# A change to a kernel

A Trainium2 kernel in raw Bass. Each change is traced through the code before it is run; then its result is given, and at the end why.

## The inputs

The reference program's inputs, by name, type and shape:

~~~text
x: float32 [6250, 256]
src: int32 [100000]
dst: int32 [100000]
L0_gnn_W: float32 [512, 256]
L0_gnn_b: float32 [256]
L0_mix_t: float32 [4]
L0_mix_w_qkv: float32 [256, 384]
L0_mix_mem_kv: float32 [2, 4, 32, 4]
L0_mix_w_out: float32 [128, 256]
L0_mix_b_out: float32 [256]
L0_mix_g_out: float32 [256]
L0_mix_g_pre: float32 [256]
L0_ffn_Wr: float32 [256, 8]
L0_ffn_br: float32 [8]
L0_ffn_ln_g: float32 [8, 256]
L0_ffn_ln_b: float32 [8, 256]
L0_ffn_W1: float32 [8, 256, 1024]
L0_ffn_b1: float32 [8, 1024]
L0_ffn_W2: float32 [8, 1024, 256]
L0_ffn_b2: float32 [8, 256]
~~~

## The kernel

This version passes the check below. Parts that the changes do not touch are left out, as marked.

~~~python
from contextlib import ExitStack
import concourse.bass as bass
from concourse import mybir
F32 = mybir.dt.float32
BF16 = mybir.dt.bfloat16
F32R = mybir.dt.float32r
I32 = mybir.dt.int32
U32 = mybir.dt.uint32
ALU = mybir.AluOpType
ACT = mybir.ActivationFunctionType
AX = mybir.AxisListType.X
ds = bass.ds
P = 128
# ... lines 14 to 30 left out
RT = 6
FIRST, SECOND = 3, 4
GROUP_AT = [0, FIRST] + list(range(FIRST + SECOND, NT, RT))
GROUP_LEN = [FIRST, SECOND] + [RT] * (len(GROUP_AT) - 2)
# ... lines 35 to 41 left out
EXPERTS, HIDDEN = 8, 1024
# ... lines 43 to 46 left out
PAYW = 266
W_AT, ID_AT = D, D + EXPERTS
# ... lines 49 to 58 left out
    def after(self, ins):
        self.count = self.count + 1
        ins.then_inc(self.sem, 1)
        self.eng.wait_ge(self.sem, self.count)
# ... lines 63 to 83 left out
def build_program(nc, x, src, dst, gnn_W, gnn_b, w_qkv, mem_kv, w_out, b_out, g_out, g_pre,
                  Wr, br, ln_g, ln_b, W1, b1, W2, b2, out):
    ctx = ExitStack()
    with ctx:
# ... lines 88 to 148 left out
        acc, acc_r = shared("acc", [P, NT + 1, PAYW])
        acc_flat = acc[:, :, :].rearrange("p t w -> p (t w)")
# ... lines 151 to 153 left out
        S, S_r = shared("S", [P, 2, S_GROUP, P])
# ... lines 155 to 174 left out
        before = sb("before", [P, P], BF16)
# ... lines 176 to 184 left out
        cnt = sb("cnt", [P, EXPERTS], BF16)
# ... lines 186 to 238 left out
        eoff = tiny(EXPERTS)
# ... lines 240 to 287 left out
        mv, ixf, posf = tiny3(RT, 2), tiny3(RT, 2), tiny3(RT, 2)
        posi = [tiny3(RT, 2).bitcast(I32) for _ in range(2)]
# ... lines 290 to 292 left out
        oh1, oh2, wv, wt, rk, pp = (small4[:, k * RT * EXPERTS:(k + 1) * RT * EXPERTS].rearrange("p (t e) -> p t e", e=EXPERTS)
                                    for k in range(6))
        picked = sb("picked", [P, RT, EXPERTS], BF16)
        dcnt = sb("dcnt", [P, EXPERTS])
        bank = [ctx.enter_context(nc.psum_tensor(f"bank{i}", [P, 512], F32)) for i in range(8)]
        x_bank, z_bank = bank[0:LN_BUFS], bank[LN_BUFS:2 * LN_BUFS]
        names = """consts_pool consts_dve kv_weights_in kv_weights acc_zeroed weights_in neigh_in dve_links act_links sort_links edges_written edges_in
# ... lines 300 to 309 left out
            lg_mm pick_ready e2_ready rank_mm pay_ready
# ... lines 311 to 360 left out
        def pad_rows(eng, e):
            r = eng.value_load(padpos_i[0:1, e:e + 1], min_val=0, max_val=PADROW - MT)
            eng.dma_start(bucket_d[ds(r, MT), :].rearrange("(j p) w -> p j w", p=P),
                          padrow.rearrange("p (o w) -> p o w", o=1).to_broadcast([P, 2, PAYW])).then_inc(s["pads_out"], 16)
# ... lines 365 to 368 left out
        def _(sp):
            def load_x(n):
                t0, nt = tiles_of(n)
                until(sp, x_in[n % X_AHEAD], 16 * (n // X_AHEAD))
                if n < LN_UNITS - 1:
                    sp.dma_start(x_all[:, t0:t0 + nt, :], x_t[:, t0:t0 + nt, :]).then_inc(x_in[n % X_AHEAD], 16)
# ... lines 375 to 388 left out
                sp.dma_start(edges_d[EFULL + 1:EROWS, k, :], epad[0:1, k * D:k * D + nr * P].rearrange("p (r e) -> p r e", e=P)).then_inc(w, 16)
            for n in range(8, LN_UNITS):
                load_x(n)
            def store_z(n):
                t0, nt = tiles_of(n)
                z_taken(sp, n)
                sp.dma_start(z_t[:, t0:t0 + nt, :], zs[n % LN_BUFS][:, 0:nt, :]).then_inc(z_out[n % LN_BUFS], 16)
            for n in range(8):
                store_z(n)
            sp.wait_ge(s["ecol_ready"], 1)
            sp.dma_start(step_d.rearrange("(p j) -> p j", j=STEPS_J), dcol).then_inc(s["step_rows_out"], 16)
            for n in range(8, 10):
                store_z(n)
            sp.wait_ge(s["step_rows_out"], 16)
            sp.wait_ge(w, 16 * 8)
            sp.dma_start(drow_flat, step_d.rearrange("(o n) -> o n", o=1)).then_inc(s["drow_in"], 16)
            for n in range(10, LN_UNITS):
                store_z(n)
            for t in range(NT):
                sp.wait_ge(s["xa_ready"], t + 1)
                sp.dma_start(xnT_d[t], xTs[:, :]).then_inc(s["xa_out"], 16)
            def load_s(t):
                n = P if t < NT - 1 else TAIL
                sp.dma_start(sB[0:n, :], x[t * P:t * P + n, :]).then_inc(s["sb_in"], 16)
            sp.wait_ge(s["kv_mm"], NT)
            sp.wait_ge(s["xa_out"], 16 * NT)
            sp.dma_start(xTs[:, :], xnT_d[0]).then_inc(s["xb_in"], 16)
            load_s(0)
            def store_b(t):
                sp.wait_ge(s["bu_ready"], t + 1)
                sp.dma_start(bu_d[ds(t, 1), :, 0:D].rearrange("o p d -> (o p) d"), b_s).then_inc(s["bu_out"], 16)
            def io_b(t, first=False, last=False):
                if not last:
                    sp.wait_ge(s["qu_mm"], t + 1)
                    sp.dma_start(xTs[:, :], xnT_d[ds(t + 1, 1)].rearrange("o p d -> (o p) d")).then_inc(s["xb_in"], 16)
                sp.wait_ge(s["qu_evac"], t + 1)
                sp.dma_start(bu_d[ds(t, 1), :, D:2 * D].rearrange("o p d -> (o p) d"), u_s).then_inc(s["u_out"], 16)
                if not first:
                    store_b(t - 1)
                    load_s(t)
            def io_load(t, to, frm):
                io_b(t)
                sp.dma_start(to, frm).then_inc(s["w1_in"], 16)
            def w1_of(e):
                return (w1s[:, ds(e * (DC * HIDDEN), DC * HIDDEN)].rearrange("p (c n) -> p c n", c=DC),
                        W1[ds(e, 1)].rearrange("o (c p) n -> p (o c) n", p=P))
            def store_split(e, q, n):
                sp.wait_ge(s["w2_split"], n + 1)
                for to, frm in ((w2hi_d, w2hi), (w2lo_d, w2lo)):
                    sp.dma_start(to[ds(e, 1), :, q * QW:(q + 1) * QW].rearrange("o p n -> (o p) n"), frm).then_inc(s["w2_out"], 16)
            def io_split(t, q):
                io_b(t)
                n = t - SPLIT_AT
                e = n - q * EXPERTS
                if e > 0:
                    store_split(e - 1, q, n - 1)
                elif q > 0:
                    store_split(EXPERTS - 1, q - 1, n - 1)
                sp.dma_start(w2raw.rearrange("p (c n) -> p c n", n=D),
                             w2_parts[ds(e, 1), q].rearrange("o p c n -> p (o c) n")).then_inc(s["w2raw_in"], 16)
            io_b(0, first=True)
            sp.wait_ge(s["M2_ready"], 1)
            for t in range(1, SPLIT_AT):
                io_load(t, *w1_of(t - 1))
            for t in range(SPLIT_AT, SPLIT_END):
                io_split(t, (t - SPLIT_AT) // EXPERTS)
            io_b(SPLIT_END)
            store_split(EXPERTS - 1, SPLITS - 1, EXPERTS * SPLITS - 1)
            sp.wait_ge(s["w2_out"], 32 * EXPERTS * SPLITS)
            def load_ub(g):
                u, b = (v[:, 0:GROUP_LEN[g], :] for v in ub_of[g])
                t0, nt = GROUP_AT[g], GROUP_LEN[g]
                sp.dma_start(u, bu_t[:, t0:t0 + nt, D:2 * D]).then_inc(pair["u_in"][g % 2], 16)
                sp.dma_start(b, bu_t[:, t0:t0 + nt, 0:D]).then_inc(pair["b_in"][g % 2], 16)
            load_ub(0)
            load_ub(1)
            for t in range(SPLIT_END + 1, NT - 1):
                io_b(t)
            io_b(NT - 1, last=True)
            store_b(NT - 1)
# ... lines 469 to 479 stand in the diff
                            sp.wait_ge(pair["scattered"][k % 2], scattered_by(k))
                    load_ub(g + 2)
            sp.wait_ge(s["padpos_ready"], 1)
            for e in range(0, EXPERTS, 2):
                pad_rows(sp, e)
            sp.wait_ge(s["zrows"], 16 * 3)
            sp.wait_ge(s["pads_out"], 16 * EXPERTS)
            for h in range(2):
                sp.wait_ge(pair["scattered"][h], SCATTERED[h])
            sp.wait_ge(s["moetab_set"], 1)
            def load_xe(t, h, turn):
                r = sp.value_load(moetab[0:1, ds(t, 1)], min_val=0, max_val=PADROW)
                until(sp, s["xe_free"], t - 1)
                sp.dma_start(xe[h], bucket_d[ds(r, MT), :].rearrange("(j p) w -> p j w", p=P)).then_inc(pair["xe_in"][h], 16)
            def load_xes(turn):
                for h in range(2):
                    load_xe(2 * turn + h, h, turn)
            repeat(sp, None, load_xes, 0, MOE_TILES // 2)
            sp.wait_ge(s["y_add"], 16 * 2 * MOE_TILES)
        @block.gpsimd
        def _(pool):
            def iota_f(ap, pattern, base, mult):
                return pool.iota(ap, pattern=pattern, base=base, channel_multiplier=mult, allow_small_or_imprecise_dtypes=True)
            iota_f(iota[:, :], [[1, P]], 0, 0)
            iota_f(pcol, [[0, 1]], 0, 1)
            iota_f(thrL, [[P, NT]], 0, 0)
            iota_f(thrF, [[P, NT]], P, 0)
            iota_f(svals, [[1, STEPS_J]], 0, STEPS_J)
            iota_f(eoff, [[CAP, EXPERTS]], 0, 0)
            iota_f(iota8, [[1, EXPERTS]], 0, 0)
            iota_f(padpos, [[CAP, EXPERTS]], 0, 1)
            iota_f(idcol, [[P, NT]], 0, 1).then_inc(s["consts_pool"], 1)
            def sort_places():
                pool.wait_ge(s["unsorted_ready"], 2)
                with pool.If(pool.value_load(flag[0:1, 0:1], min_val=0, max_val=1) > 0):
                    def place(row):
                        pool.wait_ge(s["row_pos"], row + 1)
                        stand_alone(pool, s["waits_passed"])
                        for k in range(2):
                            pool.indirect_dma_start(out=edges_d.rearrange("r k (e o) -> (r k e) o", o=1),
                                                    out_offset=bass.IndirectOffsetOnAxis(ap=at_i[:, k:k + 1], axis=0),
                                                    in_=edge[:, k:k + 1], in_offset=None).then_inc(s["row_out"], 16)
                    repeat(pool, None, place, 0, EROWS)
                    pool.wait_ge(s["row_out"], 32 * EROWS)
            def step_rows():
                pool.wait_ge(s["ecol_ready"], 1)
                for j in range(STEPS_J):
                    pool.indirect_dma_start(out=steps_e[:, j].rearrange("p k e -> p (k e)"), out_offset=None,
                                            in_=edges_d.rearrange("r k e -> r (k e)"),
                                            in_offset=bass.IndirectOffsetOnAxis(ap=ecol_i[:, j:j + 1], axis=0)
                                            ).then_inc(s["steps_in"], 16)
            sort_places()
            pool.wait_ge(s["edges_written"], 8 * 16)
            step_rows()
            pool.wait_ge(s["tables_ready"], 2)
            z_stored(pool)
            for step in range(STEP_BLOCK * BLOCKS):
                half, k = step // STEP_BLOCK % 2, step % STEP_BLOCK
                if k % S_GROUP == 0:
                    until(pool, s["p_ready"], step - 2 * STEP_BLOCK + S_GROUP)
                    stand_alone(pool, s["waits_passed"])
                pool.indirect_dma_start(out=G_half[half][:, k, 0:D], out_offset=None, in_=z_d[:, :],
                                        in_offset=bass.IndirectOffsetOnAxis(ap=srcT[:, step:step + 1], axis=0)
                                        ).then_inc(g_in[half][k // S_GROUP], 16)
            def scatters(g):
                pool.wait_ge(s["pay_ready"], g + 1)
                stand_alone(pool, s["waits_passed"])
                for tt in range(GROUP_LEN[g]):
                    t = GROUP_AT[g] + tt
                    n = TAIL if t == NT - 1 else P
                    for c in range(2):
                        pool.indirect_dma_start(out=bucket_d[:, :],
                                                out_offset=bass.IndirectOffsetOnAxis(ap=posi[g % 2][0:n, tt, c:c + 1], axis=0),
                                                in_=acc[0:n, t, :], in_offset=None).then_inc(pair["scattered"][g % 2], 16)
            pool.wait_ge(s["late_free"], 1)
            for j in range(2):
                pool.dma_start(bucket_d[PADROW + j * P:PADROW + (j + 1) * P, :], padrow).then_inc(s["zrows"], 16)
            pool.dma_start(out[NT * P:NT * P + P, :], padrow[:, 0:D]).then_inc(s["zrows"], 16)
            pool.wait_ge(s["w2_out"], 32 * EXPERTS * SPLITS)
            w2_after = {1: (2, 3), 2: (7,), 4: (6,), 5: (4, 5), 7: (0, 1)}
# ... lines 560 to 571 left out
            def add_y(t, par, j):
# ... lines 573 to 575 left out
                pool.indirect_dma_start(out=out[:, :], out_offset=bass.IndirectOffsetOnAxis(ap=nid[par][:, j:j + 1], axis=0),
                                        in_=ys[par][:, j, :], in_offset=None, compute_op=ALU.add).then_inc(s["y_add"], 16)
# ... lines 578 to 588 left out
        def _(act):
# ... lines 590 to 602 left out
            def unit_sd(n):
                t0, nt = tiles_of(n)
                act.wait_ge(s["var_ready"], n + 1)
                act.activation(rstd[:, t0:t0 + nt], mean_var[:, t0:t0 + nt, 1], ACT.Sqrt, bias=eps_ln).then_inc(s["ln_sd"], 1)
            def norm_x(to, t):
                return act.activation(to, x_all[:, t, :], ACT.Identity, scale=rstd[:, t:t + 1], bias=mean_var[:, t, 0:1])
            def unit_xn(n):
                t0, nt = tiles_of(n)
                act.wait_ge(s["ln_ready"], n + 1)
                until(act, s["xnT_mm"], n + 1 - LN_BUFS)
                for tt in range(nt):
                    a = norm_x(xn[n % LN_BUFS][:, tt, :], t0 + tt)
# ... lines 615 to 629 left out
            def zero_acc(n):
                w = 2 * PAYW
                return act.activation(acc_flat[:, n * w:(n + 1) * w], zero1.to_broadcast([P, w]), ACT.Copy)
# ... lines 633 to 677 left out
            def late_weights():
                for to, frm in ((w_qu[:, :, HID:HID + D], gnn_W[0:D, :].rearrange("(c p) n -> p c n", p=P)),
                                (w_qu[:, :, 0:HID], w_qkv[:, 0:HID].rearrange("(c p) n -> p c n", p=P)),
                                (bg_bc[:, :], gnn_b.rearrange("(o d) -> o d", o=1).to_broadcast([P, D])),
                                (bo_bc[:, :], b_out.rearrange("(o d) -> o d", o=1).to_broadcast([P, D])),
                                (go_bc[:, :], g_out.rearrange("(o d) -> o d", o=1).to_broadcast([P, D])),
                                (br_bc, br.rearrange("(o d) -> o d", o=1).to_broadcast([P, EXPERTS])),
# ... lines 685 to 765 left out
            def r_relu(g):
                t0, nt = GROUP_AT[g], GROUP_LEN[g]
                for first in range(0, nt, 3):
                    act.wait_ge(s["y_ready"], part(g, first // 3))
                    y = acc[:, t0 + first:t0 + min(first + 3, nt), 0:D]
                    a = act.activation(y, y, ACT.Relu)
                L.after(a)
                for tt in range(nt):
                    a = act.activation(squares[:, tt, :], acc[:, t0 + tt, 0:D], ACT.Square, accum_out=ss6[:, tt:tt + 1])
# ... lines 775 to 780 left out
            def r_pay(g):
                t0, nt = GROUP_AT[g], GROUP_LEN[g]
                act.wait_ge(s["scale_ready"], g + 1)
                act.wait_ge(pair["x1_out"][g % 2], 16 * (g // 2 + 1))
                for tt in range(nt):
                    x1 = acc[:, t0 + tt, 0:D]
# ... lines 787 to 850 left out
        def _(dve):
# ... lines 852 to 863 left out
            dve.memset(cnt[:, :], 0.0)
# ... lines 865 to 874 left out
            for k in range(3):
                a = dve.tensor_scalar(pm[32 * k:32 * k + 32], pcol[32 * k:32 * k + 32], -32.0 * k, None, ALU.add)
            L.after(a)
            def stats(n):
                t0, nt = tiles_of(n)
                dve.wait_ge(x_in[n % X_AHEAD], 16 * (n // X_AHEAD + 1))
                for tt in range(nt):
                    a = dve.bn_stats(bst6[:, 2 * (n % LN_BUFS) + tt, :], x_all[:, t0 + tt, :])
                L.after(a)
                stand_alone(dve, s["waits_passed"])
                for tt in range(nt):
                    a = dve.bn_aggr(mean_var[:, t0 + tt, :], bst6[:, 2 * (n % LN_BUFS) + tt, :])
                a.then_inc(s["var_ready"], 1)
            def scales(n):
                t0, nt = tiles_of(n)
                r = rstd[:, t0:t0 + nt]
                dve.wait_ge(s["ln_sd"], n + 1)
                L.after(dve.reciprocal(r, r))
                mean = mean_var[:, t0:t0 + nt, 0:1]
                dve.scalar_tensor_tensor(out=mean, in0=mean, scalar=-1.0, in1=r.rearrange("p (t o) -> p t o", o=1),
                                         op0=ALU.mult, op1=ALU.mult).then_inc(s["ln_ready"], 1)
# ... lines 896 to 901 left out
            def sort_check():
# ... lines 903 to 912 left out
                L.after(dve.tensor_reduce(bad[0:EP, 0:1], steps_flat[0:EP, 0:n + EJ - 1], AX, ALU.max))
# ... lines 914 to 918 left out
            def sort_edges():
# ... lines 920 to 929 left out
                def count(b):
                    SL.after(dve.tensor_scalar(steps_flat[0:EP, 0:EJ * P], tiles, iota[0:EP, ds(b, 1)], None, ALU.is_equal))
                    SL.after(dve.tensor_reduce(hot[0:EP, ds(b, 1)], steps_flat[0:EP, 0:EJ * P], AX, ALU.add))
# ... lines 933 to 936 left out
                SL.after(dve.tensor_tensor_scan(cum, ones_f[:, 0:BUCKETS], ranks, 0.0, ALU.mult, ALU.add))
                SL.after(dve.tensor_tensor(base, cum, ranks, ALU.subtract))
                def sort_row(row):
# ... lines 940 to 944 left out
                    SL.after(dve.tensor_tensor(ranks, bank[6][:, 0:BUCKETS], base, ALU.add))
                    SL.after(dve.tensor_tensor(ranks, ranks, hot, ALU.mult))
                    dve.tensor_tensor(seen, seen, hot, ALU.add)
                    SL.after(dve.tensor_reduce(pos_f, ranks, AX, ALU.add))
# ... lines 949 to 951 left out
                    SL.after(dve.scalar_tensor_tensor(out=pos_f, in0=row_f, scalar=float(P), in1=pos_f, op0=ALU.mult, op1=ALU.add))
                    dve.tensor_copy(at_i[:, 0:1], pos_f)
                    dve.tensor_scalar(at_i[:, 1:2], pos_f, float(P), None, ALU.add).then_inc(s["row_pos"], 1)
# ... lines 955 to 969 left out
            def step_counts():
# ... lines 971 to 974 left out
                L.after(dve.tensor_tensor_scan(cend, ones49, cr, 0.0, ALU.mult, ALU.add))
                L.after(dve.tensor_tensor(delta[:, 0:NT - 1], Lr[:, 1:NT], Fr[:, 0:NT - 1], ALU.subtract))
                for j in range(STEPS_J):
                    for k, (per_tile, col) in enumerate(((delta, ecol), (ones49, dcol))):
                        at = (2 * j + k) * NT
                        a = dve.scalar_tensor_tensor(out=junk[:, at:at + NT], in0=cend, scalar=svals[:, j:j + 1], in1=per_tile,
                                                     op0=ALU.is_le, op1=ALU.mult, accum_out=col[:, j:j + 1])
                L.after(a)
                L.after(dve.tensor_tensor(ecol, ecol, svals, ALU.add))
                dve.tensor_scalar(ecol_i, ecol, float(EROWS - 1), None, ALU.min)
                dve.tensor_scalar(d128, dcol, float(P), None, ALU.mult).then_inc(s["ecol_ready"], 1)
# ... lines 986 to 1012 left out
            L.after(dve.tensor_tensor(rstd1, mean_var[:, :, 1], rstd, ALU.mult))
            L.after(dve.tensor_tensor(rstd1, rstd1, rstd, ALU.mult))
            dve.tensor_scalar(rstd1, rstd1, float(D), None, ALU.mult).then_inc(s["rstd_ready"], 1)
# ... lines 1016 to 1018 left out
            dve.tensor_scalar(rstd1, rstd, 1.0, None, ALU.add)
            dve.tensor_scalar(r16[:, :], r16[:, :], float(D) ** 0.5, None, ALU.mult).then_inc(s["rstd_ready"], 1)
# ... lines 1021 to 1024 left out
            L.after(dve.tensor_scalar(acc_at, drow_flat, float(PAYW), None, ALU.mult))
            def build_S(group, half, slot):
                dve.tensor_tensor(S_half[half][:, slot, :, :], iota[:, :].rearrange("p (o n) -> p o n", o=1).to_broadcast([P, S_GROUP, P]),
                                  dstT[:, ds(S_GROUP * group, S_GROUP)].rearrange("p (g o) -> p g o", o=1).to_broadcast([P, S_GROUP, P]),
                                  ALU.is_equal).then_inc(s["s_built"], 1)
            def walk(i, half, hooks={}):
# ... lines 1031 to 1033 left out
                for k in range(STEP_BLOCK):
# ... lines 1035 to 1041 left out
                    dve.tensor_tensor(to, to, bank[k % 4][:, 0:ACCW], ALU.add).then_inc(s["acc_done"], 1)
# ... lines 1043 to 1046 left out
            def late_weights():
                dve.wait_ge(s["weights_in"], 16 * (N_WEIGHTS - DC - 1))
                for c in range(DC):
                    a = dve.tensor_scalar(w_qu[:, c, 0:HID], w_qu[:, c, 0:HID], gpre[:, c:c + 1], None, ALU.mult)
                a.then_inc(s["qu_weights"], 1)
            def out_weights():
                dve.tensor_scalar(go_bc[:, :], go_bc[:, :], float(D) ** 0.5, None, ALU.mult)
# ... lines 1054 to 1063 left out
            dve.tensor_copy(acc[:, 0:NT, ID_AT:ID_AT + 1].rearrange("p t o -> p (t o)"), idcol)
# ... lines 1065 to 1080 left out
            dve.tensor_reduce(km1, bank[6][:, 0:P], AX, ALU.max)
            L.after(dve.tensor_reduce(km2, kmem, AX, ALU.max))
            L.after(dve.tensor_tensor(km1, km1, km2, ALU.max))
            dve.tensor_copy(kmaxb, km1.to_broadcast([P, HID])).then_inc(s["km_ready"], 1)
# ... lines 1085 to 1087 left out
            def sub_k(g, nt=8, rows=P):
                until(dve, s["ctx_mm"], g + 0)
                dve.wait_ge(s["kv_act"], NT)
                dve.tensor_tensor(ek[0:rows, 0:nt, :], kv_all[0:rows, ds(8 * g, nt), 0:HID],
                                  kmaxrow[0:rows].rearrange("p (o d) -> p o d", o=1).to_broadcast([rows, nt, HID]),
# ... lines 1093 to 1098 left out
            dve.scalar_tensor_tensor(out=ctxs, in0=bank[5][:, 0:HID], scalar=rS, in1=headmask,
                                     op0=ALU.mult, op1=ALU.mult).then_inc(s["ctx_ready"], 1)
# ... lines 1101 to 1105 left out
            def heads(v):
                return v.rearrange("p (h o) -> p h o", o=1).to_broadcast([P, HEADS, HD])
            def b_q1(t):
                dve.wait_ge(s["qu_mm"], t + 1)
                L.after(dve.tensor_scalar(q_s, bank[4][:, 0:HID], r16[:, ds(t, 1)], None, ALU.mult))
                L.after(dve.tensor_reduce(qm, q4, AX, ALU.max))
                dve.tensor_tensor(q4, q4, heads(qm), ALU.subtract).then_inc(s["q_sub"], 1)
                until(dve, s["u_out"], 16 * t)
                dve.tensor_tensor(u_s, bank[4][:, HID:HID + D], bg_bc[:, :], ALU.add).then_inc(s["qu_evac"], 1)
            def b_q2(t):
                dve.wait_ge(s["q_exp"], t + 1)
                L.after(dve.tensor_reduce(qsum, q4, AX, ALU.add))
                L.after(dve.reciprocal(rq, qsum))
                dve.tensor_tensor(q4, q4, heads(rq), ALU.mult).then_inc(s["q_ready"], 1)
            def b_o1(t):
                dve.wait_ge(s["o_mm"], t + 1)
                dve.tensor_tensor(o_s, bank[6][:, P:P + D], bo_bc[:, :], ALU.add).then_inc(s["o_evac"], 1)
            def b_o2(t):
# ... lines 1124 to 1128 left out
                L.after(dve.scalar_tensor_tensor(out=o_s, in0=o_s, scalar=rnB, in1=go_bc[:, :], op0=ALU.mult, op1=ALU.mult))
                dve.tensor_tensor(b_s, o_s, sB[:, :], ALU.add).then_inc(s["bu_ready"], 1)
# ... lines 1131 to 1137 left out
            def b_fold(e, n):
                dve.wait_ge(s["bf_mm"], 2 * e + n + 1)
                c = bacc[0:EXPERTS, n * 512:(n + 1) * 512]
                dve.scalar_tensor_tensor(out=c, in0=bank[5][0:EXPERTS, :], scalar=ident[0:EXPERTS, ds(e, 1)],
                                         in1=c, op0=ALU.mult, op1=ALU.add).then_inc(s["bf_evac"], 1)
# ... lines 1143 to 1155 left out
                hk[7] = lambda: b_fold(e, 1)
                return hk
            walk(B0, B0 % 2, b_hooks(0, True))
            for first, end, hooks in ((1, SPLIT_AT + 1, b_hooks), (SPLIT_AT + 1, 16, with_split(b_hooks)), (16, 24, with_split(fold_hooks)),
                                      (24, SPLIT_END + 1, with_split(b_hooks)), (SPLIT_END + 1, NT, b_hooks)):
                blocks(lambda i, h, turn: walk(i, h, hooks(i - B0)), B0 + first, B0 + end)
                if end == 24:
                    dve.wait_ge(s["b1_mm"], 1)
                    dve.tensor_copy(b1T[:, :].rearrange("p (e c) -> p c e", c=HC),
                                    bank[5][:, 0:HC * EXPERTS].rearrange("p (c e) -> p c e", e=EXPERTS))
            walk(B0 + NT, (B0 + NT) % 2, {1: lambda: b_o1(NT - 1), 6: lambda: b_o2(NT - 1)})
            blocks(lambda i, h, turn: walk(i, h), B0 + NT + 1, BLOCKS)
            dve.wait_ge(s["acc_done"], STEP_BLOCK * BLOCKS)
            deg = acc[:, 0:NT, D:D + 1].rearrange("p t o -> p (t o)")
            L.after(dve.tensor_scalar(rdeg[:, :], deg, 1.0, None, ALU.max))
            L.after(dve.reciprocal(rdeg[:, :], rdeg[:, :]))
            def r_y(g):
                t0, nt = GROUP_AT[g], GROUP_LEN[g]
                dve.wait_ge(pair["u_in"][g % 2], 16 * (g // 2 + 1))
                for tt in range(nt):
                    y = acc[:, t0 + tt, 0:D]
                    a = dve.scalar_tensor_tensor(out=y, in0=y, scalar=rdeg[:, t0 + tt:t0 + tt + 1], in1=ub_of[g][0][:, tt, :],
                                                 op0=ALU.mult, op1=ALU.add)
                    if tt % 3 == 2 or tt == nt - 1:
                        a.then_inc(s["y_ready"], 1)
            def r_x1(g):
                t0, nt = GROUP_AT[g], GROUP_LEN[g]
                dve.wait_ge(s["nrm_ready"], g + 1)
                dve.wait_ge(pair["b_in"][g % 2], 16 * (g // 2 + 1))
                L.after(dve.tensor_scalar(rn[:, 0:nt], nrm[:, 0:nt], TINY, None, ALU.max))
                L.after(dve.reciprocal(rn[:, 0:nt], rn[:, 0:nt]))
                for tt in range(nt):
                    x1 = acc[:, t0 + tt, 0:D]
                    a = dve.scalar_tensor_tensor(out=x1, in0=x1, scalar=rn[:, tt:tt + 1], in1=ub_of[g][1][:, tt, :],
                                                 op0=ALU.mult, op1=ALU.add)
                a.then_inc(s["x1_ready"], 1)
                dve.wait_ge(s["x1_ready"], g + 1)
                for tt in range(nt):
                    a = dve.bn_stats(st6[:, tt, :], acc[:, t0 + tt, 0:D])
                L.after(a)
                stand_alone(dve, s["waits_passed"])
                for tt in range(nt):
                    a = dve.bn_aggr(mv[:, tt, :], st6[:, tt, :])
                L.after(a)
                dve.tensor_scalar(ve[:, 0:nt, 0:1], mv[:, 0:nt, 1:2], EPS_LN, None, ALU.add)
                dve.tensor_scalar(ve[:, 0:nt, 1:2], mv[:, 0:nt, 1:2], 1.0 + EPS_LN, EPS_LN * EPS_LN, ALU.mult, ALU.add
                                  ).then_inc(s["ve_ready"], 1)
            def r_scale(g):
                nt = GROUP_LEN[g]
                dve.wait_ge(s["sd_done"], g + 1)
                L.after(dve.reciprocal(rsd[:, 0:nt, :], sd[:, 0:nt, :]))
                dve.tensor_tensor(ratio[:, 0:nt].rearrange("p (t o) -> p t o", o=1), sd[:, 0:nt, 1:2], rsd[:, 0:nt, 0:1], ALU.mult)
                dve.scalar_tensor_tensor(out=nbias[:, 0:nt].rearrange("p (t o) -> p t o", o=1), in0=mv[:, 0:nt, 0:1], scalar=-1.0,
                                         in1=rsd[:, 0:nt, 1:2], op0=ALU.mult, op1=ALU.mult).then_inc(s["scale_ready"], 1)
            def r_pick(g):
                nt, tail = GROUP_LEN[g], g == GROUPS - 1
                dve.wait_ge(s["lg_mm"], g + 1)
                L.after(dve.tensor_tensor(lg[:, 0:nt, :], bank[6][:, 0:nt * EXPERTS].rearrange("p (t e) -> p t e", e=EXPERTS),
                                          ratio[:, 0:nt].rearrange("p (t o) -> p t o", o=1).to_broadcast([P, nt, EXPERTS]), ALU.mult))
                L.after(dve.tensor_tensor(lg[:, 0:nt, :], lg[:, 0:nt, :],
                                          br_bc.rearrange("p (o e) -> p o e", o=1).to_broadcast([P, nt, EXPERTS]), ALU.add))
                stand_alone(dve, s["waits_passed"])
                for tt in range(nt):
                    a = dve.max(mx[:, tt, :], lg[:, tt, :])
                L.after(a)
                stand_alone(dve, s["waits_passed"])
                for tt in range(nt):
                    a = dve.max_index(ix[:, tt, :].bitcast(U32), mx[:, tt, :], lg[:, tt, :])
                L.after(a)
                L.after(dve.tensor_copy(ixf[:, 0:nt, :], ix[:, 0:nt, 0:2].bitcast(U32)))
                i8 = iota8.rearrange("p (o e) -> p o e", o=1).to_broadcast([P, nt, EXPERTS])
                dve.tensor_tensor(oh1[:, 0:nt, :], i8, ixf[:, 0:nt, 0:1].to_broadcast([P, nt, EXPERTS]), ALU.is_equal)
                L.after(dve.tensor_tensor(oh2[:, 0:nt, :], i8, ixf[:, 0:nt, 1:2].to_broadcast([P, nt, EXPERTS]), ALU.is_equal))
                if tail:
                    L.after(dve.memset(picked[:, nt - 1, :], 0.0))
                    L.after(dve.tensor_tensor(picked[0:TAIL, nt - 1, :], oh1[0:TAIL, nt - 1, :], oh2[0:TAIL, nt - 1, :], ALU.add))
                n = nt - 1 if tail else nt
                L.after(dve.tensor_tensor(picked[:, 0:n, :], oh1[:, 0:n, :], oh2[:, 0:n, :], ALU.add))
                dve.tensor_tensor(dl[:, 0:nt], mx[:, 0:nt, 1], mx[:, 0:nt, 0], ALU.subtract).then_inc(s["pick_ready"], 1)
            def r_place(g):
# ... lines 1236 to 1251 stand in the diff
                L.after(dve.tensor_tensor(w2[:, 0:nt], e2[:, 0:nt], w1[:, 0:nt], ALU.mult))
                def per_row(v):
# ... lines 1254 to 1260 stand in the diff
            dve.memset(picked[:, :, :], 0.0)
            L.after(dve.memset(padrow, 0.0))
            dve.tensor_scalar(padrow[:, ID_AT:ID_AT + 1], pcol, float(NT * P), None, ALU.add).then_inc(s["late_free"], 1)
            r_x1(0)
            r_scale(0)
            for g in range(1, GROUPS):
                r_x1(g)
                if g + 1 < GROUPS:
                    r_y(g + 1)
                r_pick(g - 1)
                r_scale(g)
                r_place(g - 1)
            r_pick(GROUPS - 1)
            r_place(GROUPS - 1)
            cf, ntf, ce = (rk[:, k, :] for k in range(3))
            ci, dl8, j8 = pp[:, 0, :].bitcast(I32), pp[:, 1, :], pp[:, 2, :]
            rc, ec = ss6[:, 0:1], ss6[:, 1:2]
            dve.wait_ge(s["mtab_cnt"], 1)
            L.after(dve.tensor_copy(cf, bank[5][:, 64:64 + EXPERTS]))
            dve.tensor_tensor(padpos_i, padpos, cf, ALU.add).then_inc(s["padpos_ready"], 1)
            L.after(dve.tensor_scalar(ci, cf, float(MT - 1), None, ALU.add))
            L.after(dve.tensor_scalar(ci, ci, 8, None, ALU.logical_shift_right))
            L.after(dve.tensor_copy(ntf, ci))
            L.after(dve.tensor_tensor_scan(ce, ones49[:, 0:EXPERTS], ntf, 0.0, ALU.mult, ALU.add))
            L.after(dve.tensor_scalar(dl8, ntf, -float(MT), float(CAP), ALU.mult, ALU.add))
            L.after(dve.scalar_tensor_tensor(out=j8, in0=ce, scalar=pcol, in1=dl8, op0=ALU.is_le, op1=ALU.mult, accum_out=rc))
            L.after(dve.scalar_tensor_tensor(out=j8, in0=ce, scalar=pcol, in1=ones49[:, 0:EXPERTS], op0=ALU.is_le, op1=ALU.mult, accum_out=ec))
            L.after(dve.scalar_tensor_tensor(out=rc, in0=pcol, scalar=float(MT), in1=rc, op0=ALU.mult, op1=ALU.add))
            dve.tensor_scalar(tile_table[:, 0:1], rc, float(PADROW), None, ALU.min)
            dve.tensor_scalar(tile_table[:, 1:2], ec, float(EXPERTS - 1), None, ALU.min).then_inc(s["mtab_ready"], 1)
            dve.wait_ge(s["mtab_mm"], 1)
            dve.wait_ge(pair["scattered"][0], scattered_by(0))
            dve.tensor_copy(moetab[0:1, :], bank[6][0:1, 0:2 * P]).then_inc(s["moetab_set"], 1)
            for g in (1, 2):
                dve.wait_ge(pair["scattered"][g % 2], scattered_by(g))
            L.after(dve.memset(sel[:, :, :], 0.0))
            for e in range(EXPERTS):
                a = dve.tensor_scalar(sel[0:96, e, :], pm[0:96].to_broadcast([96, P]), float(e), None, ALU.is_equal)
            a.then_inc(s["sel_ready"], 1)
            dve.wait_ge(s["moetab_set"], 1)
            dve.wait_ge(s["fold_done"], 2 * EXPERTS)
            for g in (W1_FREE - 1, W1_FREE):
                dve.wait_ge(pair["scattered"][g % 2], scattered_by(g))
            def first_weights(t, q, e):
                dve.wait_ge(s["w1hi_ready"], MOE_PARTS * t + q + 1)
                cols = slice(q * PART, (q + 1) * PART)
                dve.tensor_tensor(w1lo[:, :, cols].bitcast(F32R), w1_part(e, q), w1hi[:, :, cols], ALU.subtract).then_inc(s["w1_ready"], 1)
            def turned(t, par, e):
                dve.wait_ge(s["xT2_mm"], t + 1)
                until(dve, s["h_mm"], MOE_PARTS * (t - 1))
                L.after(dve.tensor_copy(xhi[par].bitcast(F32R), bank[4][:, :]))
                dve.tensor_copy(b1c[par], b1T[:, ds(e * HC, HC)])
                dve.tensor_tensor(xlo[par].bitcast(F32R), bank[4][:, :], xhi[par], ALU.subtract).then_inc(s["xs_ready"], 1)
            def take_rows(t, par, e):
                dve.tensor_copy(wid[par][:, :, 0:1], xe[par][:, :, ds(W_AT + e, 1)])
                dve.tensor_copy(wid[par][:, :, 1:2], xe[par][:, :, ID_AT:ID_AT + 1]).then_inc(s["xe_free"], 1)
            def weigh(t, par):
                dve.wait_ge(s["l2_done"], MOE_PARTS * (t + 1))
                dve.wait_ge(s["xe_free"], t + 1)
                until(dve, s["y_add"], 32 * (t - 1))
                dve.tensor_copy(nid[par].rearrange("p (j o) -> p j o", o=1), wid[par][:, :, 1:2])
                for j in range(2):
                    a = dve.tensor_scalar(ys[par][:, j, :], bank[6 + par][:, j * D:(j + 1) * D], wid[par][:, j, 0:1], None, ALU.mult)
                a.then_inc(s["ys_ready"], 1)
            def moe(i, par):
                if in_range(i, 1):
                    e_rows = expert_of(dve, i + 1)
                if in_range(i, -1):
                    weigh(i - 1, 1 - par)
                if in_range(i, 1):
                    if in_range(i, -1):
                        dve.wait_ge(s["ys_ready"], i)
                    take_rows(i + 1, 1 - par, e_rows)
                if in_range(i, 2):
                    e = expert_of(dve, i + 2)
                for q in range(MOE_PARTS):
                    if in_range(i, 2):
                        first_weights(i + 2, q, e)
                    if in_range(i, 1):
                        dve.wait_ge(s["h_hi"], MOE_PARTS * (i + 1) + q + 1)
# ... lines 1341 to 1351 left out
        def _(pe):
# ... lines 1353 to 1515 left out
            def r_turn(g):
                t0, nt = GROUP_AT[g], GROUP_LEN[g]
                for half in range((nt + 2) // 3):
                    pe.wait_ge(s["pay_x"], part(g, half))
                    for tt in range(3 * half, min(3 * half + 3, nt)):
                        at = (tt - 3 * half) % 2 * D
                        for c in range(DC):
                            m = pe.transpose(bank[2 * half + (tt - 3 * half) // 2][:, at + c * P:at + (c + 1) * P],
                                             acc[:, t0 + tt, c * P:(c + 1) * P], ident[:, :])
# ... lines 1525 to 1536 left out
            def r_rank(g):
                pe.wait_ge(s["pick_ready"], g + 1)
                for tt in range(GROUP_LEN[g]):
                    to = bank[5][:, tt * EXPERTS:(tt + 1) * EXPERTS]
                    pe.matmul(to, before[:, :], picked[:, tt, :], start=True, stop=False)
                    for b in range(tt):
                        pe.matmul(to, ones_b[:, :], picked[:, b, :], start=False, stop=False)
                    m = pe.matmul(to, ones_b[:, :], cnt[:, :], start=False, stop=True)
                m.then_inc(s["rank_mm"], 1)
# ... lines 1546 to 1552 left out
            pe.wait_ge(s["pay_ready"], GROUPS)
            pe.matmul(bank[5][:, 64:64 + EXPERTS], ones_b[:, :], cnt[:, :], start=True, stop=True).then_inc(s["mtab_cnt"], 1)
# ... lines 1555 to 1558 left out
            for _ in range(WARM):
                pe.matmul(bank[7][:, :], before[:, :], ones_b[:, :].rearrange("p (o n) -> p o n", o=1).to_broadcast([P, 4, P]),
# ... lines 1561 to 1586 left out
            def layer2(t, par, q, e):
                n = MOE_PARTS * t + q
                to = [bank[6 + par][:, j * D:(j + 1) * D] for j in range(2)]
                if q == 0:
                    until(pe, s["ys_ready"], t - 1)
                    pe.matmul(bank[6 + par][:, :], sel[:, ds(e, 1), :].rearrange("p o n -> p (o n)"),
                              brows[:, :].rearrange("p (o d) -> p o d", o=1).to_broadcast([P, 2, D]), start=True, stop=False,
# ... lines 1594 to 1654 left out
~~~

## The check

Each version is built for the chip and then run in the instruction-level simulator with its race detector on. The run must end, and the outputs must be finite and agree with the reference within bounds. A version can fail by a data race, a semaphore race, a deadlock, NaN or inf, wrong values, a read of memory that it has not written, or a refusal by the build. The simulator fills memory that was never written with NaN and refuses most reads of bytes that still belong to an earlier tile.

## Change 1, to the kernel above

~~~diff
--- before.py
+++ after.py
@@ -469,11 +469,12 @@
             sp.wait_ge(s["u_out"], 16 * NT)
             sp.wait_ge(s["bu_out"], 16 * NT)
             load_ub(2)
-            load_ub(3)
             for g in range(GROUPS):
                 t0, nt = GROUP_AT[g], GROUP_LEN[g]
                 sp.wait_ge(s["x1_ready"], g + 1)
                 sp.dma_start(out_t[:, t0:t0 + nt, :], acc[:, t0:t0 + nt, 0:D]).then_inc(pair["x1_out"][g % 2], 16)
+                if g == 0:
+                    load_ub(3)
                 if 2 <= g <= GROUPS - 3:
                     if ub_of[g + 2] is ub_acc:
                         for k in (1, 2):
@@ -1236,16 +1237,6 @@
                 t0, nt = GROUP_AT[g], GROUP_LEN[g]
                 if g >= 2:
                     dve.wait_ge(pair["scattered"][g % 2], scattered_by(g - 2))
-                dve.tensor_reduce(dcnt[:, :], picked[:, 0:nt, :].rearrange("p t e -> p e t"), AX, ALU.add)
-                dve.wait_ge(s["rank_mm"], g + 1)
-                L.after(dve.tensor_tensor(rk[:, 0:nt, :], bank[5][:, 0:nt * EXPERTS].rearrange("p (t e) -> p t e", e=EXPERTS),
-                                          eoff.rearrange("p (o e) -> p o e", o=1).to_broadcast([P, nt, EXPERTS]), ALU.add))
-                dve.tensor_tensor(wv[:, 0:nt, :], rk[:, 0:nt, :], oh1[:, 0:nt, :], ALU.mult)
-                L.after(dve.tensor_tensor(pp[:, 0:nt, :], rk[:, 0:nt, :], oh2[:, 0:nt, :], ALU.mult))
-                dve.tensor_reduce(posf[:, 0:nt, 0], wv[:, 0:nt, :], AX, ALU.add)
-                L.after(dve.tensor_reduce(posf[:, 0:nt, 1], pp[:, 0:nt, :], AX, ALU.add))
-                dve.tensor_copy(posi[g % 2][:, 0:nt, :], posf[:, 0:nt, :])
-                dve.tensor_tensor(cnt[:, :], cnt[:, :], dcnt[:, :], ALU.add)
                 dve.wait_ge(s["e2_ready"], g + 1)
                 L.after(dve.tensor_scalar(w1[:, 0:nt], e2[:, 0:nt], 1.0, None, ALU.add))
                 L.after(dve.reciprocal(w1[:, 0:nt], w1[:, 0:nt]))
@@ -1254,7 +1245,17 @@
                     return v[:, 0:nt].rearrange("p (t o) -> p t o", o=1).to_broadcast([P, nt, EXPERTS])
                 dve.tensor_tensor(wv[:, 0:nt, :], oh1[:, 0:nt, :], per_row(w1), ALU.mult)
                 L.after(dve.tensor_tensor(wt[:, 0:nt, :], oh2[:, 0:nt, :], per_row(w2), ALU.mult))
-                dve.tensor_tensor(acc[:, t0:t0 + nt, W_AT:W_AT + EXPERTS], wv[:, 0:nt, :], wt[:, 0:nt, :], ALU.add).then_inc(s["pay_ready"], 1)
+                dve.tensor_tensor(acc[:, t0:t0 + nt, W_AT:W_AT + EXPERTS], wv[:, 0:nt, :], wt[:, 0:nt, :], ALU.add)
+                L.after(dve.tensor_reduce(dcnt[:, :], picked[:, 0:nt, :].rearrange("p t e -> p e t"), AX, ALU.add))
+                dve.wait_ge(s["rank_mm"], g + 1)
+                L.after(dve.tensor_tensor(rk[:, 0:nt, :], bank[5][:, 0:nt * EXPERTS].rearrange("p (t e) -> p t e", e=EXPERTS),
+                                          eoff.rearrange("p (o e) -> p o e", o=1).to_broadcast([P, nt, EXPERTS]), ALU.add))
+                dve.tensor_tensor(cnt[:, :], cnt[:, :], dcnt[:, :], ALU.add)
+                dve.tensor_tensor(wv[:, 0:nt, :], rk[:, 0:nt, :], oh1[:, 0:nt, :], ALU.mult)
+                L.after(dve.tensor_tensor(pp[:, 0:nt, :], rk[:, 0:nt, :], oh2[:, 0:nt, :], ALU.mult))
+                dve.tensor_reduce(posf[:, 0:nt, 0], wv[:, 0:nt, :], AX, ALU.add)
+                L.after(dve.tensor_reduce(posf[:, 0:nt, 1], pp[:, 0:nt, :], AX, ALU.add))
+                dve.tensor_copy(posi[g % 2][:, 0:nt, :], posf[:, 0:nt, :]).then_inc(s["pay_ready"], 1)
                 dve.wait_ge(s["pay_ready"], g + 1)
             r_y(0)
             r_y(1)
~~~

### Trace

1. Hunks in order.
 - SP: `load_ub(3)` leaves its place after `load_ub(2)` and is issued in the `g == 0` trip, after the `x1_out` store. It touches `ub_of[3]`, `u_in[1]` and `b_in[1]`.
 - DVE, `r_place`: the rank block (`dcnt`, `rk`, `wv`, `pp`, `posf`, `posi`, `cnt`, bank 5, the `rank_mm` wait) leaves the top.
 - DVE, `r_place`: the block comes back after the weight write into `acc[..., W_AT:W_AT+8]`. `dcnt` gains an `L.after`, `cnt` is added earlier, and `pay_ready` moves from the `acc` write to the `posi` copy.

2. Can the late `load_ub(3)` starve its reader or form a cycle? It needs `x1_ready` >= 1, posted by `r_x1(0)`. DVE runs `r_y(0)`, `r_y(1)`, then `r_x1(0)`, which wait on `u_in[0]` 16, `u_in[1]` 16 and `b_in[0]` 16, all from loads 0 and 1. The first reader is `r_y(3)` in trip g=2, waiting `u_in[1]` >= 16*(3//2+1) = 32. Nothing before it needs load 3, so no cycle arises.

3. Do the counts on the shared semaphores still name the right load? The DMA page of the Trainium skill warns that two DMAs in flight on one semaphore can fill each other's count. For `u_in[1]`, the wait for 16 in `r_y(1)` precedes the `x1_ready` post that releases load 3, so the two are now ordered. For `b_in[1]`, `r_x1(1)` waits 16 after that post, so load 3 may overlap it. Load 1 is issued before the last `io_b` tiles. The old issue point was earlier still, so the move removes overlap and adds none. Load 5 is issued at g=3 after `x1_ready` 4, past the group 3 waits.

4. Could `ub_of[3]` hold live bytes at the later time? Its definition is left out. The `ub_acc` case is guarded only for `g + 2` >= 4, with scatter waits. Load 3 formerly ran before any scatter, and no printed line writes a group 3 buffer between the two points. No conflict is shown.

5. `r_place` at g=0: `pay_ready` must cover both things `scatters` reads. The `acc` weight write is followed by `L.after(dcnt)`, whose wait passes only after in-order DVE has finished both. The `posi` copy carries the increment itself. ACT's payload columns stay covered by the `e2_ready` wait only as before; both `e2_ready` and `rank_mm` waits still precede the post.

6. Same-engine hazards, since the Vector page says that the DRAIN does not protect a read after write.
 - First `wv` and `wt`: `L.after` on `wt` waits for both before `acc` reads them.
 - Second `wv` overwrites what the `acc` add reads: two `L.after` waits (`dcnt`, `rk`) lie between.
 - `cnt` add reads `dcnt`: closed by the new `L.after`.
 - `wv`, `pp` read `rk`: closed by its `L.after`. The `posf` reduces read `wv`, `pp`: the `L.after` on `pp`.
 - `posi` copy reads `posf`: the `L.after` on the second reduce.
 - Next group's `posf` write against this copy: `dve.wait_ge(s["pay_ready"], g + 1)` at the end.

7. Is `cnt` altered while PE reads it? `r_rank(g)` reads it and posts `rank_mm`; the add stands after `wait_ge(rank_mm, g + 1)`. `r_rank(g+1)` waits `pick_ready` g+2, posted by `r_pick(g+1)`, later on DVE than `r_place(g)`. The final `mtab_cnt` matmul waits `pay_ready` GROUPS, now posted after the add with waits between. `picked` is likewise read by `dcnt` before the next `r_pick` overwrites it.

8. Bank 5: could PE refill it before the now later `rk` read? `r_rank(g+1)` needs the same later `pick_ready`; the `mtab_cnt` matmul needs `pay_ready` GROUPS, posted after `rk`. `r_turn` printed here uses banks 0 to 3. Lines 1525 to 1536 are left out.

9. `posi[g % 2]` for g=2, a middle group and the last: `wait_ge(pair["scattered"][g % 2], scattered_by(g - 2))` stays at the top, before the copy. The Pool reads finished there.

10. Does waiting `e2_ready` before `rank_mm` deadlock? Between the two old waits DVE posted only its own `L` counts, so no other engine depended on progress between them. Both now come before the same `pay_ready`. Operands, dtypes and shapes are unchanged; `dcnt` remains F32.

11. Weighing: no printed fault is found. The riskiest access is the second write of `wv` after the `acc` add, closed by `L.after(dve.tensor_reduce(dcnt...` ; next is the scatter's read of `posi`, closed by the moved `pay_ready`. The forecast is a pass, with the unseen placement of `ub_of[3]` as the residual risk.

Verdict before the run: it passes the check (chance of passing: 92 in 100).

### Result

The version passed the check. It also gave the right result on a Trainium2 chip.

## Why change 1 passed

A near version failed with a data race:

~~~text
RaceCondition: Single-core race (core 0)
READ(cnt) without proper synchronization with prior op WRITE(cnt) which is DVE instruction #2595, but this READ is only synchronized with DVE instructions through #2594.
Prior Instruction I-17811 : DVE TensorTensor out=[dt.bfloat16@cnt_set:[[8, 128], [1, 8]]] in=[dt.bfloat16@cnt_set:[[8, 128], [1, 8]], dt.float32@dcnt_set:[[8, 128], [1, 8]]] op=AluOpType.add  update:S[dve_links]++1
[cut]
~~~

From that version to this one:

~~~diff
--- before.py
+++ after.py
@@ -1251,4 +1251,5 @@
                 L.after(dve.tensor_tensor(rk[:, 0:nt, :], bank[5][:, 0:nt * EXPERTS].rearrange("p (t e) -> p t e", e=EXPERTS),
                                           eoff.rearrange("p (o e) -> p o e", o=1).to_broadcast([P, nt, EXPERTS]), ALU.add))
+                dve.tensor_tensor(cnt[:, :], cnt[:, :], dcnt[:, :], ALU.add)
                 dve.tensor_tensor(wv[:, 0:nt, :], rk[:, 0:nt, :], oh1[:, 0:nt, :], ALU.mult)
                 L.after(dve.tensor_tensor(pp[:, 0:nt, :], rk[:, 0:nt, :], oh2[:, 0:nt, :], ALU.mult))
@@ -1256,5 +1257,4 @@
                 L.after(dve.tensor_reduce(posf[:, 0:nt, 1], pp[:, 0:nt, :], AX, ALU.add))
                 dve.tensor_copy(posi[g % 2][:, 0:nt, :], posf[:, 0:nt, :]).then_inc(s["pay_ready"], 1)
-                L.after(dve.tensor_tensor(cnt[:, :], cnt[:, :], dcnt[:, :], ALU.add))
                 dve.wait_ge(s["pay_ready"], g + 1)
             r_y(0)
~~~

The fragile place is the last read of `cnt`. PE waits `pe.wait_ge(s["pay_ready"], GROUPS)` and then runs the `mtab_cnt` matmul on `cnt[:, :]`. The change moves `pay_ready` from the `acc` write to the `posi` copy, so every write that PE or Pool takes on that count must come before the copy.

Here it does. The `cnt` add stands before the `wv` and `pp` products, and the `L.after` on `pp` and on the second `posf` reduce wait before the copy posts `pay_ready`. The `acc` weight write is covered by `L.after(dve.tensor_reduce(dcnt...`.

The near version added to `cnt` after the copy. Its `L.after` raised only `dve_links`, which holds DVE, while PE could pass on `pay_ready`. The message names that add, DVE instruction #2595, with a reader synchronized only through #2594. The reader is cut; it is likely the `mtab_cnt` matmul, because `r_rank(g+1)` waits for a `pick_ready` posted after the add has been waited on. Before change 1 the add also followed the `posi` copy, but `pay_ready` came still later, on the `acc` write. The deciding rule, that the count a reader waits on must be posted no earlier than the write it needs, comes from the code and the message. The chip run of this version also gave the right result; the near version on the chip is not run.

The trace in hindsight. The forecast was right. Step 7 decided it: it names the `mtab_cnt` matmul, its wait on `pay_ready` GROUPS, and the `cnt` add with waits before the post. Step 11 then puts `wv` and `posi` forward and passes over `cnt`, the place where the near version broke. The recounted 32 for `u_in[1]` in `r_y(3)` and `x1_ready` 4 before load 5 hold. Step 4 rests on the left-out definition of `ub_of`, step 5 on left-out ACT lines behind `e2_ready`, and step 8 leaves part of PE's code open. The pass settles the doubt about `ub_of[3]` for the checked run.

To carry over. When a semaphore increment moves to another instruction inside a reordered block, list every engine that waits on it and every buffer each reads afterwards, including a final reader outside the loop such as the `mtab_cnt` matmul, and check that each write precedes the increment. A wait on the writer's own link count does not hold another engine.
